# Moving one more low-part subtraction of the scatter tail from GpSimd to VectorE, with the TensorE waits of the scatter adjusted

A Trainium2 kernel in raw Bass, reviewed for correctness before it was run.

## The reference

~~~python
import numpy as np
import jax
import jax.numpy as jnp
def _softmax(x, axis=-1):
    return jax.nn.softmax(x, axis=axis)
def _gelu(x):
    return jax.nn.gelu(x, approximate=True)
def _silu(x):
    return jax.nn.silu(x)
def _sigmoid(x):
    return jax.nn.sigmoid(x)
def _layernorm(x, axis=-1, eps=1e-05):
    m = jnp.mean(x, axis=axis, keepdims=True)
    v = jnp.var(x, axis=axis, keepdims=True)
    return (x - m) / jnp.sqrt(v + eps)
def _scatter_add(tgt, idx, src, axis=0):
    return tgt.at[idx].add(src)
def _segment_sum(src, seg, n):
    return jax.ops.segment_sum(src, seg, n)
kernel_name = 'mk_gnn_preln_d2_gnn_r32_d6fd5d'
def setup_inputs(seed: int=0):
    np.random.seed(seed)
    _w = jnp.asarray
    def _rec_inputs():
        import jax
        import jax.numpy as jnp
        _gk = jax.random.key(seed)
        x = -0.0002928 + 1 * jax.random.normal(jax.random.fold_in(_gk, 1), (256, 512), jnp.float32)
        _s = jax.random.randint(jax.random.fold_in(_gk, 2), (2048,), 0, 256, jnp.int32)
        _d = jax.random.randint(jax.random.fold_in(_gk, 3), (2048,), 0, 256, jnp.int32)
        _loop = jnp.arange(256, dtype=jnp.int32)
        src = jnp.concatenate([_s, _d, _loop])
        dst = jnp.concatenate([_d, _s, _loop])
        _o = jnp.argsort(dst, stable=True)
        src = src[_o]
        dst = dst[_o]
        edge_attr_20 = 0.000389844 + 1.00025 * jax.random.normal(jax.random.fold_in(_gk, 12), (4352, 20), jnp.float32)
        edge_attr_4 = -0.00185629 + 0.998788 * jax.random.normal(jax.random.fold_in(_gk, 13), (4352, 4), jnp.float32)
        edge_weight = jax.random.uniform(jax.random.fold_in(_gk, 15), (4352,), jnp.float32, 0.0, 0.999993)
        return (x, src, dst, edge_attr_20, edge_attr_4, edge_weight)
    x, src, dst, edge_attr_20, edge_attr_4, edge_weight = _rec_inputs()
    def _L0_gnn_setup():
        import jax, jax.numpy as jnp
        import numpy as np
        N_NODES = 256
        N_EDGES = 8192
        D_IN = 512
        D_OUT = 512
        key = jax.random.key(seed)
        k1, k2, k3 = jax.random.split(key, 3)
        x = jax.random.normal(k1, (N_NODES, D_IN), dtype=jnp.float32)
        edge_index = jax.random.randint(k2, (2, N_EDGES), 0, N_NODES, dtype=jnp.int64)
        weight = jax.random.normal(k3, (D_IN, D_OUT), dtype=jnp.float32)
        bias = jnp.zeros((D_OUT,), dtype=jnp.float32)
        return {'x': x, 'edge_index': edge_index, 'weight': weight, 'bias': bias}
    _L0_gnn_all = _L0_gnn_setup()
    _L0_gnn_in = {k: v for k, v in _L0_gnn_all.items() if k in ('weight', 'bias')}
    del _L0_gnn_all
    def _L1_gnn_setup():
        import jax, jax.numpy as jnp
        import numpy as np
        import math
        B = 128
        F = 32
        R = 20
        N = 512
        E = 8192
        LOG2 = 0.6931471805599453
        IS2 = 1.0 / math.sqrt(2.0)
        IS3 = 1.0 / math.sqrt(3.0)
        IS6 = 1.0 / math.sqrt(6.0)
        def ssp(x):
            return jax.nn.softplus(x) - LOG2
        key = jax.random.key(seed)
        ks = jax.random.split(key, 14)
        return dict(x=jax.random.normal(ks[0], (N, 4 * B), jnp.float32), idx_i=jax.random.randint(ks[1], (E,), 0, N), idx_j=jax.random.randint(ks[2], (E,), 0, N), f_ij=jax.random.normal(ks[3], (E, R), jnp.float32), rcut_ij=jax.random.uniform(ks[4], (E,), jnp.float32), Yr_ij=jax.random.normal(ks[5], (E, 4), jnp.float32), w_in2f_s=jax.random.normal(ks[6], (B, F), jnp.float32), w_in2f_v=jax.random.normal(ks[7], (B, F), jnp.float32), W1=jax.random.normal(ks[8], (R, F), jnp.float32) / math.sqrt(R), b1=jnp.zeros((F,), jnp.float32), W2=jax.random.normal(ks[9], (F, 6 * F), jnp.float32) / math.sqrt(F), b2=jnp.zeros((6 * F,), jnp.float32), w_f2o1_s=jax.random.normal(ks[10], (2 * F, B), jnp.float32), w_f2o1_v=jax.random.normal(ks[11], (2 * F, B), jnp.float32), w_f2o2_s=jax.random.normal(ks[12], (B, B), jnp.float32), w_f2o2_v=jax.random.normal(ks[13], (B, B), jnp.float32))
    _L1_gnn_all = _L1_gnn_setup()
    _L1_gnn_in = {k: v for k, v in _L1_gnn_all.items() if k in ('w_in2f_s', 'w_in2f_v', 'W1', 'b1', 'W2', 'b2', 'w_f2o1_s', 'w_f2o1_v', 'w_f2o2_s', 'w_f2o2_v')}
    del _L1_gnn_all
    return {'x': x, 'src': src, 'dst': dst, 'edge_attr_20': edge_attr_20, 'edge_attr_4': edge_attr_4, 'edge_weight': edge_weight, 'L0_gnn_weight': _L0_gnn_in['weight'], 'L0_gnn_bias': _L0_gnn_in['bias'], 'L1_gnn_w_in2f_s': _L1_gnn_in['w_in2f_s'], 'L1_gnn_w_in2f_v': _L1_gnn_in['w_in2f_v'], 'L1_gnn_W1': _L1_gnn_in['W1'], 'L1_gnn_b1': _L1_gnn_in['b1'], 'L1_gnn_W2': _L1_gnn_in['W2'], 'L1_gnn_b2': _L1_gnn_in['b2'], 'L1_gnn_w_f2o1_s': _L1_gnn_in['w_f2o1_s'], 'L1_gnn_w_f2o1_v': _L1_gnn_in['w_f2o1_v'], 'L1_gnn_w_f2o2_s': _L1_gnn_in['w_f2o2_s'], 'L1_gnn_w_f2o2_v': _L1_gnn_in['w_f2o2_v']}
def reference(x, src, dst, edge_attr_20, edge_attr_4, edge_weight, L0_gnn_weight, L0_gnn_bias, L1_gnn_w_in2f_s, L1_gnn_w_in2f_v, L1_gnn_W1, L1_gnn_b1, L1_gnn_W2, L1_gnn_b2, L1_gnn_w_f2o1_s, L1_gnn_w_f2o1_v, L1_gnn_w_f2o2_s, L1_gnn_w_f2o2_v):
    import jax
    import jax.numpy as jnp
    def _L0_gnn_ref(x, edge_index, weight, bias):
        import jax, jax.numpy as jnp
        import numpy as np
        N_NODES = 256
        N_EDGES = 8192
        D_IN = 512
        D_OUT = 512
        n = x.shape[0]
        adj = jnp.zeros((n, n), dtype=x.dtype)
        adj = adj.at[edge_index[0], edge_index[1]].set(1.0)
        adj = adj.at[edge_index[1], edge_index[0]].set(1.0)
        adj = adj + jnp.eye(n, dtype=x.dtype)
        deg = jnp.sum(adj, axis=1)
        dinv = 1.0 / jnp.sqrt(deg)
        adj = adj * dinv[:, None] * dinv[None, :]
        return adj @ (x @ weight) + bias
    def _L1_gnn_ref(x, idx_i, idx_j, f_ij, rcut_ij, Yr_ij, w_in2f_s, w_in2f_v, W1, b1, W2, b2, w_f2o1_s, w_f2o1_v, w_f2o2_s, w_f2o2_v):
        import jax, jax.numpy as jnp
        import numpy as np
        import math
        B = 128
        F = 32
        R = 20
        N = 512
        E = 8192
        LOG2 = 0.6931471805599453
        IS2 = 1.0 / math.sqrt(2.0)
        IS3 = 1.0 / math.sqrt(3.0)
        IS6 = 1.0 / math.sqrt(6.0)
        def ssp(x):
            return jax.nn.softplus(x) - LOG2
        n = x.shape[0]
        xs = x[:, :B]
        xv = x[:, B:].reshape(n, B, 3)
        hs = xs @ w_in2f_s / math.sqrt(B)
        hv = jnp.einsum('nbc,bf->nfc', xv, w_in2f_v) / math.sqrt(B)
        s = hs[idx_j]
        v = hv[idx_j]
        ys = Yr_ij[:, 0]
        yv = Yr_ij[:, 1:4]
        t_s1 = s * ys[:, None]
        t_s2 = jnp.einsum('efc,ec->ef', v, yv) * IS3
        t_v1 = s[:, :, None] * yv[:, None, :]
        t_v2 = v * ys[:, None, None]
        t_pv = jnp.cross(v, yv[:, None, :]) * IS2
        ax, ay, az = (v[..., 0], v[..., 1], v[..., 2])
        bx, by, bz = (yv[:, None, 0:1], yv[:, None, 1:2], yv[:, None, 2:3])
        bx, by, bz = (bx[..., 0], by[..., 0], bz[..., 0])
        t_q = jnp.stack([(ax * by + ay * bx) * IS2, (ay * bz + az * by) * IS2, (2.0 * az * bz - ax * bx - ay * by) * IS6, (ax * bz + az * bx) * IS2, (ax * bx - ay * by) * IS2], axis=-1)
        h = ssp(f_ij @ W1 + b1)
        Wij = (h @ W2 + b2) * rcut_ij[:, None]
        Wf = Wij.reshape(-1, F, 6)
        edge = jnp.concatenate([(t_s1 * Wf[..., 0])[..., None], (t_s2 * Wf[..., 1])[..., None], t_v1 * Wf[..., 2:3], t_v2 * Wf[..., 3:4], t_pv * Wf[..., 4:5], t_q * Wf[..., 5:6]], axis=-1)
        agg = jax.ops.segment_sum(edge.reshape(edge.shape[0], -1), idx_i, num_segments=n).reshape(n, F, 16)
        s_in = jnp.concatenate([agg[..., 0], agg[..., 1]], axis=1)
        v_in = jnp.concatenate([agg[..., 2:5], agg[..., 5:8]], axis=1)
        os1 = s_in @ w_f2o1_s / math.sqrt(2 * F)
        ov1 = jnp.einsum('nmc,mb->nbc', v_in, w_f2o1_v) / math.sqrt(2 * F)
        os1 = ssp(os1)
        os2 = os1 @ w_f2o2_s / math.sqrt(B)
        ov2 = jnp.einsum('nbc,bd->ndc', ov1, w_f2o2_v) / math.sqrt(B)
        return jnp.concatenate([os2, ov2.reshape(n, -1)], axis=-1)
    edge_index = jnp.stack([src, dst])
    h = jnp.maximum(_layernorm(x, axis=-1), 0.0)
    x = x + _L0_gnn_ref(h, edge_index, L0_gnn_weight, L0_gnn_bias)
    h = jnp.maximum(_layernorm(x, axis=-1), 0.0)
    x = x + _L1_gnn_ref(h, src, dst, edge_attr_20, edge_weight, edge_attr_4, L1_gnn_w_in2f_s, L1_gnn_w_in2f_v, L1_gnn_W1, L1_gnn_b1, L1_gnn_W2, L1_gnn_b2, L1_gnn_w_f2o1_s, L1_gnn_w_f2o1_v, L1_gnn_w_f2o2_s, L1_gnn_w_f2o2_v)
    return x
_drawn_inputs = setup_inputs
def setup_inputs(seed=0):
    import zlib
    import numpy as np
    out = dict(_drawn_inputs(seed))
    spreads = {'L0_gnn_bias': (0.0, 0.75), 'L1_gnn_b1': (0.0, 0.8), 'L1_gnn_b2': (0.0, 0.464)}
    factors = {}
    for name, (base, spread) in spreads.items():
        noise = np.random.default_rng([zlib.crc32(name.encode()), seed]).standard_normal(out[name].shape)
        drawn = base * np.exp(spread * noise) if base else spread * noise
        out[name] = jnp.asarray(drawn.astype(out[name].dtype))
    for name, factor in factors.items():
        out[name] = (out[name] * factor).astype(out[name].dtype)
    return out
~~~

## The kernel before

This version passed the check below.

~~~python
import concourse.bass as bass
from concourse import mybir
from contextlib import ExitStack
def gnn_preln_kernel(nc, x, idx, dst_row, f_t, yr, w0, bias0, w1, w2, b2, w_in, w_o1s, w_o1vt, w_o2s, w_o2v,
                     iota_eye, ident_iota, out):
    fp32 = mybir.dt.float32
    fp32r = mybir.dt.float32r
    bf16 = mybir.dt.bfloat16
    i32 = mybir.dt.int32
    ALU = mybir.AluOpType
    ACT = mybir.ActivationFunctionType
    P = 128
    N, D = x.shape
    NH = N // P
    KD = D // P
    T = idx.shape[1] // 2
    E = T * P
    TG = 4
    NG = (T + TG - 1) // TG
    F = w1.shape[1] // TG
    B = w_in.shape[0]
    C = 4 * F
    S = 8
    KF = f_t.shape[0]
    RG = 3
    RW = 4
    POOL_FILTERS = (0, 1, 3, 4)
    LATE = NG - 1
    WARM = 11
    PT = T - 8
    LN_EPS = 1e-5
    IS3 = 3.0 ** -0.5
    SB = B ** -0.5
    SF = (2 * F) ** -0.5
    def tiles(g):
        return min(TG, T - TG * g)
    ctx = ExitStack()
    with ctx:
        def sb(name, shape, dt=fp32):
            return ctx.enter_context(nc.sbuf_tensor(name, shape, dt))
        def sem(name):
            return ctx.enter_context(nc.semaphore(name))
        x_sb = sb("x_sb", [P, NH, D])
        idx_sb = sb("idx_sb", [P, 2 * T], i32)
        dst_bc = sb("dst_bc", [P, E], i32)
        f_sb = sb("f_sb", [KF, NG * P])
        yr_sb = sb("yr_sb", [P, T, 5])
        w0_sb = sb("w0_sb", [P, KD, D])
        b0_sb = sb("b0_sb", [P, D])
        w1_sb = sb("w1_sb", [KF, P])
        w2_sb = sb("w2_sb", [P, 2 * P])
        w2_hi = sb("w2_hi", [P, 2 * P], fp32r)
        w2_lo = sb("w2_lo", [P, 2 * P], fp32r)
        b2_sb = sb("b2_sb", [96, P])
        win_sb = sb("win_sb", [B, 2 * F])
        o1s_sb = sb("o1s_sb", [2 * F, B])
        o1vt_sb = sb("o1vt_sb", [B, P])
        o2s_sb = sb("o2s_sb", [B, B])
        o2v_sb = sb("o2v_sb", [B, B])
        id_iota = sb("id_iota", [P, P + NH])
        id_sb, iota_c = id_iota[:, 0:P], id_iota[:, P:P + NH]
        ie_sb = sb("ie_sb", [P, 1 + NH, N], bf16)
        iota_r, eye_sb = ie_sb[:, 0, :], ie_sb[:, 1:1 + NH, :]
        idf = sb("idf", [P, 2 * T])
        idb = sb("idb", [P, P], bf16)
        dst_b = sb("dst_b", [P, E], bf16)
        Os = sb("Os", [P, T, N], bf16)
        onehot_dst = sb("onehot_dst", [P, T * N], bf16)
        Od = onehot_dst[:, :].rearrange("p (t n) -> p t n", t=T)
        OdT = onehot_dst[:, :].rearrange("p (a e) -> p a e", a=NH)
        OsR = sb("OsR", [P, RG, TG, N], fp32r)
        st6 = sb("st6", [P, NH, 6])
        mv1 = sb("mv1", [P, NH, 2])
        h1 = sb("h1", [P, NH, D])
        h1T = sb("h1T", [P, NH, KD, P])
        xb = sb("xb", [P, NH, D])
        ve = sb("ve", [P, NH])
        neghalf = sb("neghalf", [P, 2 * NH])
        CI = sb("CI", [P, NH, N], bf16)
        A = sb("A", [P, NH, N], fp32r)
        deg = sb("deg", [P, 2 * NH])
        scales = sb("scales", [P, 2 * NH])
        dinv, s1 = scales[:, 0:NH], scales[:, NH:2 * NH]
        hW_hi = sb("hW_hi", [P, NH, D], fp32r)
        hW_lo = sb("hW_lo", [P, NH, D], fp32r)
        x1 = sb("x1", [P, NH, D])
        xsum = sb("xsum", [P, NH])
        sq = sb("sq", [P, NH])
        h2, h2T = h1, h1T
        ve2 = sb("ve2", [P, NH])
        s2 = sb("s2", [P, NH])
        Hr = sb("Hr", [P, NH, C])
        Hp = [sb(f"Hp{i}", [P, NH, C], bf16) for i in range(3)]
        za = sb("za", [P, NG * P])
        hX = sb("hX", [P, NG * P], fp32r)
        hY = sb("hY", [P, NG * P], fp32r)
        ones = sb("ones", [96, P], bf16)
        b2r = sb("b2r", [64, P])
        b2p = sb("b2p", [96, P], bf16)
        y = sb("y", [P, T, 4])
        Wsb = w0_sb
        warmup = sb("warmup", [P, 512], bf16)
        WY = sb("WY", [P, T, S * F])
        late = dst_bc[:].bitcast(fp32)
        M = late[:, 0:RG * TG * S * F].rearrange("p (o b t n) -> p o b t n", o=RG, b=2, t=TG)
        tmp = late[:, RG * TG * S * F:RG * TG * (S + 3) * F].rearrange("p (o t n) -> p o t n", o=RG, t=TG)
        Mh = sb("Mh", [P, RG, 2, TG, 4 * F], fp32r)
        Ml = sb("Ml", [P, RG, 2, TG, 4 * F], fp32r)
        aggT = sb("aggT", [P, 2, N])
        wc_sb = sb("wc_sb", [P, B])
        ta, te, te2, os1T = (za[:, i * N:(i + 1) * N] for i in range(4))
        o_sb = x_sb
        warm = sb("warm", [P, 1])
        bank = [ctx.enter_context(nc.psum_tensor(f"bank{i}", [P, 512], fp32)) for i in range(8)]
        bT = bank[2][:, :].bitcast(bf16)
        (d_x, d_idx, d_dst, d_f, d_yr, d_w0, d_b0, d_w1, d_w2, d_b2, d_win, d_o1s, d_o1v, d_o2s, d_o2v, d_id,
         d_ie, d_out) = [sem("dma_" + n) for n in
                         "x idx dst f yr w0 b0 w1 w2 b2 win o1s o1v o2s o2v id ie out".split()]
        names = ("half warmup idf idb st mv1 ve h1 tp1 h1T hW onehot onehot_p adj CI CT A degve scales hW_hi hW_lo L0 xb x1 "
                 "h2 tp2 h2T0 h2T1 sq ve2 s2 H Hp0 Hr Hp1 Hp2 z zabs zexp zln hT hhi hXlo hYlo w2hi w2lo ones b2r b2p W Wsb y WYp WYd dstb OdT "
                 "OsR G prod part MA MB MhA MhB MlA MlB MlA_late MlB_late scat scatA aggA aggT wc wcs o1 os1 ta te tl rl os1T fin os2 ov o")
        q = {n: sem("s_" + n) for n in names.split()}
        zb = (bank[2], bank[3], bank[7])
        gbank = (bank[0], bank[1], bank[7])
        def weighted(g):
            own = [i for i in range(NG) if (i in POOL_FILTERS) == (g in POOL_FILTERS)]
            return q["WYp" if g in POOL_FILTERS else "WYd"], own.index(g) + 1
        def weight_filters(eng, wait_ge, g):
            t0, n = TG * g, tiles(g)
            w = Wsb[:, g % RW, 0:n * P].rearrange("p (t k f) -> p t k f", t=n, k=4)
            wy = WY[:, t0:t0 + n, :].rearrange("p t (k f) -> p t k f", k=S)
            yv = y[:, t0:t0 + n, 1:4].unsqueeze(3).broadcast_to((P, n, 3, F))
            y0 = y[:, t0:t0 + n, 0:1].unsqueeze(3).broadcast_to((P, n, 2, F))
            wait_ge(q["Wsb"], g + 1)
            wait_ge(q["y"], 1)
            eng.tensor_tensor(wy[:, :, 0:8:4, :], w[:, :, 0:2, :], y0, ALU.mult)
            eng.tensor_tensor(wy[:, :, 1:4, :], w[:, :, 2:3, :].broadcast_to((P, n, 3, F)), yv, ALU.mult)
            eng.tensor_tensor(wy[:, :, 5:8, :], w[:, :, 3:4, :].broadcast_to((P, n, 3, F)), yv,
                              ALU.mult).then_inc(weighted(g)[0], 1)
        block = ctx.enter_context(nc.Block())
        @block.sync
        def _(sp):
            sp.dma_start(idx_sb[:], idx).then_inc(d_idx, 16)
            sp.dma_start(w1_sb[:], w1).then_inc(d_w1, 16)
            sp.dma_start(x_sb[:, :, :], x.rearrange("(a p) d -> p a d", p=P)).then_inc(d_x, 16)
            sp.dma_start(w0_sb[:, :, :], w0.rearrange("(k p) n -> p k n", p=P)).then_inc(d_w0, 16)
            sp.dma_start(b0_sb[:], bias0.broadcast_to((P, D))).then_inc(d_b0, 16)
            sp.dma_start(win_sb[:], w_in).then_inc(d_win, 16)
            sp.dma_start(o1s_sb[:], w_o1s).then_inc(d_o1s, 16)
            sp.dma_start(dst_bc[:], dst_row.broadcast_to((P, E))).then_inc(d_dst, 16)
            sp.dma_start(o1vt_sb[:], w_o1vt).then_inc(d_o1v, 16)
            sp.dma_start(o2s_sb[:], w_o2s).then_inc(d_o2s, 16)
            sp.dma_start(o2v_sb[:], w_o2v).then_inc(d_o2v, 16)
            for a in range(NH):
                sp.wait_ge(q["ov"], a + 1)
                sp.dma_start(out[a * P:(a + 1) * P, B:], o_sb[:, a, B:]).then_inc(d_out, 16)
            sp.wait_ge(d_out, 16 * (NH + 1))
        @block.scalar
        def _(act):
            act.dma_start(ie_sb[:, :, :], iota_eye).then_inc(d_ie, 16)
            act.dma_start(f_sb[:], f_t).then_inc(d_f, 16)
            act.dma_start(id_iota[:], ident_iota).then_inc(d_id, 16)
            act.dma_start(w2_sb[:], w2).then_inc(d_w2, 16)
            act.dma_start(b2_sb[:], b2).then_inc(d_b2, 16)
            act.dma_start(yr_sb[:, :, :], yr).then_inc(d_yr, 16)
            nc.scalar.preload_act_table_set("natural_log_exp_and_others")
            def absolute(c):
                lo, hi = 512 * c, min(512 * (c + 1), NG * P)
                act.wait_ge(q["z"], c + 1)
                nc.scalar.activation(za[:, lo:hi], zb[c][:, 0:hi - lo], ACT.Abs).then_inc(q["zabs"], 1)
            absolute(0)
            for a in range(NH):
                act.wait_ge(q["tp1"], a + 1)
                nc.scalar.activation(h1T[:, a, :, :], bank[(6, 1)[a]][:, :], ACT.Copy).then_inc(q["h1T"], 1)
            absolute(1)
            absolute(2)
            act.wait_ge(d_w2, 16)
            nc.scalar.activation(w2_hi[:], w2_sb[:], ACT.Copy).then_inc(q["w2hi"], 1)
            act.wait_ge(q["zabs"], 3)
            nc.scalar.activation(za[:], za[:], ACT.Exp, scale=-1.0).then_inc(q["zexp"], 1)
            act.wait_ge(q["zexp"], 1)
            act.wait_ge(q["half"], 1)
            nc.scalar.activation(za[:], za[:], ACT.Ln, bias=warm[:, 0:1], scale=0.5).then_inc(q["zln"], 1)
            act.wait_ge(q["hT"], 3)
            nc.scalar.activation(hX[0:64, :], za[0:64, :], ACT.Copy).then_inc(q["hhi"], 1)
            nc.scalar.activation(hY[64:128, :], za[64:128, :], ACT.Copy).then_inc(q["hhi"], 1)
            act.wait_ge(d_dst, 16)
            nc.scalar.activation(dst_b[:], dst_bc[:], ACT.Copy).then_inc(q["dstb"], 1)
            def scatter_onehots(g):
                t0, n = TG * g, tiles(g)
                act.wait_ge(q["onehot"], 2 * min(t0 + n, PT))
                if t0 + n > PT:
                    act.wait_ge(q["onehot_p"], 2 * (t0 + n - PT))
                if g >= RG:
                    act.wait_ge(q["scat"], g - RG + 1)
                nc.scalar.activation(OsR[:, g % RG, 0:n, :], Os[:, t0:t0 + n, :], ACT.Copy).then_inc(q["OsR"], 1)
            scatter_onehots(0)
            scatter_onehots(1)
            def filters_out(g):
                act.wait_ge(q["W"], g + 1)
                if g == 0:
                    act.wait_ge(q["hW"], NH)
                if g >= RW:
                    act.wait_ge(*weighted(g - RW))
                n = tiles(g)
                nc.scalar.activation(Wsb[:, g % RW, 0:n * P], bank[3 - g % 2][:, 0:n * P], ACT.Copy).then_inc(q["Wsb"], 1)
            act.wait_ge(q["scales"], 1)
            for a in range(NH):
                act.wait_ge(q["hW"], a + 1)
                nc.scalar.activation(hW_hi[:, a, :], bank[a][:, :], ACT.Copy, scale=s1[:, a:a + 1]).then_inc(q["hW_hi"], 1)
            filters_out(0)
            filters_out(1)
            act.wait_ge(q["h2"], 1)
            nc.scalar.activation(za[:, 0:D], h2[:, 0, :], ACT.Square, accum_out=sq[:, 0:1]).then_inc(q["sq"], 1)
            act.wait_ge(q["tp2"], 1)
            nc.scalar.activation(h2T[:, 0, :, :], bank[6][:, :], ACT.Relu).then_inc(q["h2T0"], 1)
            act.wait_ge(q["h2"], 2)
            act.wait_ge(q["sq"], 1)
            nc.scalar.activation(za[:, 0:D], h2[:, 1, :], ACT.Square, accum_out=sq[:, 1:2]).then_inc(q["sq"], 1)
            for g in range(2, 5):
                filters_out(g)
            scatter_onehots(2)
            filters_out(5)
            for g in range(NG):
                n = tiles(g)
                o = g % RG
                act.wait_ge(q["MB"], g + 1)
                if g >= RG:
                    act.wait_ge(q["scat"], g - RG + 1)
                nc.scalar.activation(Mh[:, o, 1, 0:n, :], M[:, o, 1, 0:n, :], ACT.Copy).then_inc(q["MhB"], 1)
                act.wait_ge(q["MA"], g + 1)
                nc.scalar.activation(Mh[:, o, 0, 0:n, :], M[:, o, 0, 0:n, :], ACT.Copy).then_inc(q["MhA"], 1)
                if g == 1:
                    act.wait_ge(q["wc"], 1)
                    nc.scalar.activation(wc_sb[:], bank[6][:, 0:B], ACT.Copy, scale=SF * SB).then_inc(q["wcs"], 1)
                if RG <= g + 1 < NG:
                    scatter_onehots(g + 1)
                if g in (0, 1, 3):
                    filters_out({0: 6, 1: 7, 3: 8}[g])
            act.wait_ge(q["scat"], NG)
            nc.scalar.activation(aggT[:, 1, :], bank[5][:, 0:N], ACT.Copy).then_inc(q["aggT"], 1)
            act.wait_ge(q["os1"], 1)
            nc.scalar.activation(ta[:], bank[2][:, 0:N], ACT.Abs, scale=SF).then_inc(q["ta"], 1)
            act.wait_ge(q["ta"], 1)
            nc.scalar.activation(te[:], ta[:], ACT.Exp, scale=-1.0).then_inc(q["te"], 1)
            act.wait_ge(q["te"], 1)
            nc.scalar.activation(ta[:], te[:], ACT.Ln, bias=warm[:, 0:1], scale=0.5).then_inc(q["tl"], 1)
            act.wait_ge(q["o"], NH)
            act.dma_start(out.rearrange("(a p) d -> p a d", p=P)[:, :, 0:B], o_sb[:, :, 0:B]).then_inc(d_out, 16)
        @block.gpsimd
        def _(pool):
            nc.gpsimd.memset(warm[:], 0.5).then_inc(q["half"], 1)
            nc.gpsimd.memset(neghalf[:], -0.5).then_inc(q["half"], 1)
            nc.gpsimd.memset(ones[:], 1.0).then_inc(q["ones"], 1)
            pool.wait_ge(d_ie, 16)
            pool.wait_ge(q["idf"], 1)
            for t in range(PT, T):
                nc.gpsimd.tensor_scalar(Os[:, t, :], iota_r, idf[:, t:t + 1], None, ALU.is_equal).then_inc(q["onehot_p"], 1)
                nc.gpsimd.tensor_scalar(Od[:, t, :], iota_r, idf[:, T + t:T + t + 1], None,
                                        ALU.is_equal).then_inc(q["onehot_p"], 1)
            pool.wait_ge(d_b2, 16)
            nc.gpsimd.tensor_copy(b2p[:], b2_sb[:]).then_inc(q["b2p"], 1)
            pool.wait_ge(q["b2p"], 1)
            nc.gpsimd.tensor_tensor(b2r[:], b2_sb[0:64, :], b2p[0:64, :], ALU.subtract).then_inc(q["b2r"], 1)
            pool.wait_ge(q["b2r"], 1)
            nc.gpsimd.tensor_copy(b2p[0:64, :], b2r[:]).then_inc(q["b2p"], 1)
            pool.wait_ge(q["b2p"], 2)
            nc.gpsimd.tensor_tensor(b2p[0:32, :], b2r[0:32, :], b2p[0:32, :], ALU.subtract).then_inc(q["b2p"], 1)
            pool.wait_ge(q["b2p"], 3)
            pool.wait_ge(d_b0, 16)
            pool.wait_ge(d_x, 16)
            nc.gpsimd.tensor_tensor(xb[:, :, :], x_sb[:, :, :], b0_sb[:].unsqueeze(1).broadcast_to((P, NH, D)),
                                    ALU.add).then_inc(q["xb"], 1)
            pool.wait_ge(q["degve"], 1)
            pool.wait_ge(q["half"], 2)
            nc.gpsimd.tensor_tensor(scales[:], deg[:], neghalf[:], ALU.pow).then_inc(q["scales"], 1)
            pool.wait_ge(d_yr, 16)
            nc.gpsimd.tensor_tensor(y[:, :, :], yr_sb[:, :, 0:4], yr_sb[:, :, 4:5].broadcast_to((P, T, 4)),
                                    ALU.mult).then_inc(q["y"], 1)
            weight_filters(nc.gpsimd, pool.wait_ge, 0)
            pool.wait_ge(q["sq"], NH)
            nc.gpsimd.tensor_scalar(ve2[:], sq[:], B / D, LN_EPS * D * D * B, ALU.mult, ALU.add).then_inc(q["ve2"], 1)
            pool.wait_ge(q["ve2"], 1)
            nc.gpsimd.tensor_tensor(s2[:], ve2[:], neghalf[:, 0:NH], ALU.pow).then_inc(q["s2"], 1)
            weight_filters(nc.gpsimd, pool.wait_ge, 1)
            weight_filters(nc.gpsimd, pool.wait_ge, 3)
            weight_filters(nc.gpsimd, pool.wait_ge, 4)
            for g in range(LATE):
                n = tiles(g)
                o = g % RG
                pool.wait_ge(q["MhB"], g + 1)
                if g >= RG:
                    pool.wait_ge(q["scat"], g - RG + 1)
                nc.gpsimd.tensor_tensor(Ml[:, o, 1, 0:n, :], M[:, o, 1, 0:n, :], Mh[:, o, 1, 0:n, :].bitcast(fp32),
                                        ALU.subtract).then_inc(q["MlB"], 1)
                pool.wait_ge(q["MhA"], g + 1)
                nc.gpsimd.tensor_tensor(Ml[:, o, 0, 0:n, :], M[:, o, 0, 0:n, :], Mh[:, o, 0, 0:n, :].bitcast(fp32),
                                        ALU.subtract).then_inc(q["MlA"], 1)
        @block.vector
        def _(dve):
            def onehots(t0, t1):
                for t in range(t0, t1):
                    nc.vector.tensor_scalar(Os[:, t, :], iota_r, idf[:, t:t + 1], None, ALU.is_equal).then_inc(q["onehot"], 1)
                    nc.vector.tensor_scalar(Od[:, t, :], iota_r, idf[:, T + t:T + t + 1], None,
                                            ALU.is_equal).then_inc(q["onehot"], 1)
            nc.vector.memset(warmup[:], 0.0).then_inc(q["warmup"], 1)
            dve.wait_ge(d_idx, 16)
            nc.vector.tensor_copy(idf[:], idx_sb[:]).then_inc(q["idf"], 1)
            dve.wait_ge(q["idf"], 1)
            dve.wait_ge(d_ie, 16)
            onehots(0, 6)
            dve.wait_ge(d_x, 16)
            for a in range(NH):
                nc.vector.bn_stats(st6[:, a, :], x_sb[:, a, :]).then_inc(q["st"], 1)
                dve.wait_ge(q["st"], a + 1)
                nc.vector.bn_aggr(mv1[:, a, :], st6[:, a, :]).then_inc(q["mv1"], 1)
                dve.wait_ge(q["mv1"], a + 1)
                nc.vector.tensor_scalar(h1[:, a, :], x_sb[:, a, :], mv1[:, a, 0:1], 0.0, ALU.subtract,
                                        ALU.max).then_inc(q["h1"], 1)
            nc.vector.tensor_scalar(ve[:], mv1[:, :, 1], LN_EPS, None, ALU.add).then_inc(q["ve"], 1)
            onehots(6, 16)
            dve.wait_ge(d_id, 16)
            nc.vector.tensor_copy(idb[:], id_sb).then_inc(q["idb"], 1)
            dve.wait_ge(q["w2hi"], 1)
            nc.vector.tensor_tensor(w2_lo[:], w2_sb[:], w2_hi[:].bitcast(fp32), ALU.subtract).then_inc(q["w2lo"], 1)
            dve.wait_ge(d_o1s, 16)
            nc.vector.tensor_scalar(o1s_sb[F:2 * F, :], o1s_sb[F:2 * F, :], IS3, None, ALU.mult).then_inc(q["o1"], 1)
            dve.wait_ge(q["zln"], 1)
            for c in range(3):
                lo, hi = 512 * c, min(512 * (c + 1), NG * P)
                nc.vector.scalar_tensor_tensor(za[:, lo:hi], zb[c][:, 0:hi - lo], 0.0, za[:, lo:hi],
                                               ALU.max, ALU.add).then_inc(q["hT"], 1)
            onehots(16, PT)
            dve.wait_ge(q["hhi"], 1)
            nc.vector.tensor_tensor(hX[64:128, :], za[0:64, :], hX[0:64, :].bitcast(fp32), ALU.subtract).then_inc(q["hXlo"], 1)
            dve.wait_ge(q["adj"], 1)
            for a in range(NH):
                nc.vector.scalar_tensor_tensor(CI[:, a, :], bank[4 + a][:, 0:N], 1.0, eye_sb[:, a, :], ALU.min,
                                               ALU.add).then_inc(q["CI"], 1)
            dve.wait_ge(q["CT"], 1)
            for a in range(NH):
                dve.wait_ge(q["CI"], a + 1)
                nc.vector.scalar_tensor_tensor(A[:, a, :], bT[:, a * N:(a + 1) * N], 0.0, CI[:, a, :], ALU.add,
                                               ALU.max, accum_out=deg[:, a:a + 1]).then_inc(q["A"], 1)
            dve.wait_ge(q["A"], NH)
            dve.wait_ge(q["ve"], 1)
            nc.vector.tensor_tensor(deg[:, NH:2 * NH], deg[:, 0:NH], ve[:], ALU.mult).then_inc(q["degve"], 1)
            def node_onehots(a, c):
                lo, hi = c * E // 2, (c + 1) * E // 2
                nc.vector.tensor_scalar(OdT[:, a, lo:hi], dst_b[:, lo:hi], iota_c[:, a:a + 1], None,
                                        ALU.is_equal).then_inc(q["OdT"], 1)
            dve.wait_ge(q["hhi"], 2)
            nc.vector.tensor_tensor(hY[0:64, :], za[64:128, :], hY[64:128, :].bitcast(fp32),
                                    ALU.subtract).then_inc(q["hYlo"], 1)
            dve.wait_ge(q["dstb"], 1)
            node_onehots(0, 0)
            for a in range(NH):
                dve.wait_ge(q["hW_hi"], a + 1)
                nc.vector.scalar_tensor_tensor(hW_lo[:, a, :], bank[a][:, :], s1[:, a:a + 1],
                                               hW_hi[:, a, :].bitcast(fp32), ALU.mult, ALU.subtract).then_inc(q["hW_lo"], 1)
            node_onehots(1, 0)
            dve.wait_ge(q["xb"], 1)
            for a in range(NH):
                dve.wait_ge(q["L0"], a + 1)
                nc.vector.scalar_tensor_tensor(x1[:, a, :], bank[4 + a][:, :], dinv[:, a:a + 1], xb[:, a, :], ALU.mult,
                                               ALU.add, accum_out=xsum[:, a:a + 1]).then_inc(q["x1"], 1)
                dve.wait_ge(q["x1"], a + 1)
                nc.vector.tensor_scalar(h2[:, a, :], x1[:, a, :], float(D), xsum[:, a:a + 1], ALU.mult,
                                        ALU.subtract).then_inc(q["h2"], 1)
            node_onehots(0, 1)
            dve.wait_ge(q["tp2"], 2)
            nc.vector.tensor_scalar(h2T[:, 1, :, :], bank[7][:, :].rearrange("p (k n) -> p k n", k=KD), 0.0, None,
                                    ALU.max).then_inc(q["h2T1"], 1)
            dve.wait_ge(q["s2"], 1)
            for a in range(NH):
                dve.wait_ge(q["H"], a + 1)
                nc.vector.tensor_scalar(Hp[0][:, a, :], bank[6 + a][:, 0:C], s2[:, a:a + 1], None,
                                        ALU.mult).then_inc(q["Hp0"], 1)
                if a == 0:
                    node_onehots(1, 1)
            for a in range(NH):
                dve.wait_ge(q["Hp0"], a + 1)
                nc.vector.scalar_tensor_tensor(Hr[:, a, :], bank[6 + a][:, 0:C], s2[:, a:a + 1], Hp[0][:, a, :], ALU.mult,
                                               ALU.subtract).then_inc(q["Hr"], 1)
            for a in range(NH):
                dve.wait_ge(q["Hr"], a + 1)
                nc.vector.tensor_copy(Hp[1][:, a, :], Hr[:, a, :]).then_inc(q["Hp1"], 1)
            for a in range(NH):
                dve.wait_ge(q["Hp1"], a + 1)
                nc.vector.tensor_tensor(Hp[2][:, a, :], Hr[:, a, :], Hp[1][:, a, :], ALU.subtract).then_inc(q["Hp2"], 1)
            weight_filters(nc.vector, dve.wait_ge, 2)
            for g in range(NG):
                t0, n, o = TG * g, tiles(g), g % RG
                G = gbank[o][:, 0:n * C].rearrange("p (t c f) -> p t c f", t=n, c=4)
                wy = WY[:, t0:t0 + n, :].rearrange("p t (k f) -> p t k f", k=S)
                mA, mB = (M[:, o, b, 0:n, :].rearrange("p t (k f) -> p t k f", k=4) for b in range(2))
                tc = tmp[:, o, 0:n, :].rearrange("p t (c f) -> p t c f", c=3)
                dve.wait_ge(q["G"], g + 1)
                dve.wait_ge(*weighted(g))
                if g >= RG:
                    dve.wait_ge(q["MlA"], g - RG + 1)
                sn = G[:, :, 0:1, :]
                nc.vector.tensor_tensor(mB[:, :, 0:4:2, :], sn.broadcast_to((P, n, 2, F)), wy[:, :, 2:4, :], ALU.mult)
                nc.vector.tensor_tensor(mB[:, :, 1:4:2, :], G[:, :, 2:4, :], wy[:, :, 4:5, :].broadcast_to((P, n, 2, F)),
                                        ALU.mult).then_inc(q["MB"], 1)
                nc.vector.tensor_tensor(tc, G[:, :, 1:4, :], wy[:, :, 5:8, :], ALU.mult).then_inc(q["part"], 1)
                nc.vector.tensor_tensor(mA[:, :, 0:4:2, :], sn.broadcast_to((P, n, 2, F)), wy[:, :, 0:2, :], ALU.mult)
                nc.vector.tensor_tensor(mA[:, :, 3, :], G[:, :, 1, :], wy[:, :, 4, :], ALU.mult).then_inc(q["prod"], 1)
                dve.wait_ge(q["part"], g + 1)
                nc.vector.tensor_reduce(mA[:, :, 1, :], tc.rearrange("p t c f -> p t f c"), mybir.AxisListType.X,
                                        ALU.add).then_inc(q["MA"], 1)
                if 1 <= g <= 4:
                    weight_filters(nc.vector, dve.wait_ge, g + 4)
            for b, high, low in ((0, "MhA", "MlA_late"), (1, "MhB", "MlB_late")):
                o, n = LATE % RG, tiles(LATE)
                dve.wait_ge(q[high], LATE + 1)
                nc.vector.tensor_tensor(Ml[:, o, b, 0:n, :], M[:, o, b, 0:n, :], Mh[:, o, b, 0:n, :].bitcast(fp32),
                                        ALU.subtract).then_inc(q[low], 1)
            dve.wait_ge(q["scatA"], 1)
            nc.vector.tensor_copy(aggT[:, 0, :], bank[4][:, 0:N]).then_inc(q["aggA"], 1)
            dve.wait_ge(q["ta"], 1)
            nc.vector.tensor_scalar(te2[:], bank[2][:, 0:N], SF, 0.0, ALU.mult, ALU.max).then_inc(q["rl"], 1)
            for a in range(NH):
                dve.wait_ge(q["fin"], a + 1)
                ov = o_sb[:, a, B:].rearrange("p (d c) -> p c d", c=3)
                xv = x1[:, a, B:].rearrange("p (d c) -> p c d", c=3)
                xz = bank[a][:, 0:2 * B].rearrange("p (c d) -> p c d", c=2)
                nc.vector.tensor_tensor(ov[:, 0:3:2, :], xz, xv[:, 0:3:2, :], ALU.add)
                nc.vector.tensor_tensor(ov[:, 1, :], bank[6 + a][:, 0:B], xv[:, 1, :], ALU.add).then_inc(q["ov"], 1)
                if a == 0:
                    dve.wait_ge(q["tl"], 1)
                    dve.wait_ge(q["rl"], 1)
                    nc.vector.tensor_tensor(os1T[:], te2[:], ta[:], ALU.add).then_inc(q["os1T"], 1)
            for a in range(NH):
                dve.wait_ge(q["os2"], a + 1)
                nc.vector.scalar_tensor_tensor(o_sb[:, a, 0:B], bank[2 + a][:, 0:B], SB, x1[:, a, 0:B], ALU.mult,
                                               ALU.add).then_inc(q["o"], 1)
        @block.tensor
        def _(pe):
            pe.wait_ge(q["warmup"], 1)
            for _ in range(WARM):
                nc.tensor.matmul(bank[0][:, :], warmup[:, 0:P], warmup[:], start=True, stop=True)
            pe.wait_ge(d_f, 16)
            pe.wait_ge(d_w1, 16)
            def hidden(c):
                lo, hi = 512 * c, min(512 * (c + 1), NG * P)
                nc.tensor.matmul(zb[c][:, 0:hi - lo], w1_sb[:], f_sb[:, lo:hi], start=True, stop=True).then_inc(q["z"], 1)
            def adjacency(ts):
                for t in ts:
                    if t < PT:
                        pe.wait_ge(q["onehot"], 2 * t + 2)
                    else:
                        pe.wait_ge(q["onehot_p"], 2 * (t - PT) + 2)
                    for a in range(NH):
                        last = nc.tensor.matmul(bank[4 + a][:, 0:N], Os[:, t, a * P:(a + 1) * P], Od[:, t, :],
                                                start=(t == 0), stop=(t == PT - 1))
                if t == PT - 1:
                    last.then_inc(q["adj"], 1)
            hidden(0)
            hidden(1)
            pe.wait_ge(d_id, 16)
            for a in range(NH):
                pe.wait_ge(q["h1"], a + 1)
                for k in range(KD):
                    last = nc.tensor.transpose(bank[(6, 1)[a]][:, k * P:(k + 1) * P], h1[:, a, k * P:(k + 1) * P], id_sb)
                last.then_inc(q["tp1"], 1)
                if a == 0:
                    adjacency(range(0, 3))
            hidden(2)
            pe.wait_ge(d_w0, 16)
            def first_layer(a, k0, k1):
                pe.wait_ge(q["h1T"], a + 1)
                for k in range(k0, k1):
                    last = nc.tensor.matmul(bank[a][:, :], h1T[:, a, k, :], w0_sb[:, k, :], start=(k == 0), stop=(k == KD - 1))
                if k1 == KD:
                    last.then_inc(q["hW"], 1)
            def filters(g):
                n = tiles(g)
                if g == 0:
                    pe.wait_ge(q["hXlo"], 1)
                    pe.wait_ge(q["hYlo"], 1)
                    pe.wait_ge(q["w2lo"], 1)
                    pe.wait_ge(q["b2p"], 3)
                    pe.wait_ge(q["ones"], 1)
                if g == 1:
                    pe.wait_ge(q["A"], NH)
                if g >= 2:
                    pe.wait_ge(q["Wsb"], g - 1)
                ps = bank[3 - g % 2][:, 0:n * P]
                nc.tensor.matmul(ps, ones[:], b2p[:].unsqueeze(1).broadcast_to((96, n, P)), start=True, stop=False)
                for i, stack in enumerate((hX, hY)[0:n // 2]):
                    for part in (w2_hi, w2_lo):
                        last = nc.tensor.matmul(ps[:, 2 * P * i:2 * P * (i + 1)], stack[:, g * P:(g + 1) * P], part[:],
                                                start=False, stop=(2 * i + 2 == n and part is w2_lo))
                last.then_inc(q["W"], 1)
            first_layer(0, 0, KD)
            adjacency([*range(3, 6), *range(PT, T - 3), *range(6, 16), T - 3, T - 2, *range(16, 22), T - 1,
                       *range(22, PT)])
            first_layer(1, 0, 1)
            pe.wait_ge(q["idb"], 1)
            pe.wait_ge(q["CI"], NH)
            for a in range(NH):
                for b in range(NH):
                    last = nc.tensor.transpose(bT[:, a * N + b * P:a * N + (b + 1) * P], CI[:, b, a * P:(a + 1) * P], idb[:])
            last.then_inc(q["CT"], 1)
            first_layer(1, 1, KD)
            filters(0)
            for p, (part, ready) in enumerate(((hW_hi, "hW_hi"), (hW_lo, "hW_lo"))):
                for b in range(NH):
                    pe.wait_ge(q[ready], b + 1)
                    for a in range(NH):
                        last = nc.tensor.matmul(bank[4 + a][:, :], A[:, b, a * P:(a + 1) * P], part[:, b, :],
                                                start=(b == 0 and p == 0), stop=(b == NH - 1 and p == 1))
                        if b == NH - 1 and p == 1:
                            last.then_inc(q["L0"], 1)
            filters(1)
            filters(2)
            def transposes(a):
                pe.wait_ge(q["h2"], a + 1)
                for k in range(4):
                    src = h2[:, a, 0:B] if k == 0 else h2[:, a, B:].rearrange("p (b c) -> p c b", c=3)[:, k - 1, :]
                    last = nc.tensor.transpose(bank[6 + a][:, k * P:(k + 1) * P], src, id_sb)
                last.then_inc(q["tp2"], 1)
            def node_channels(a):
                pe.wait_ge(q[("h2T0", "h2T1")[a]], 1)
                for k in range(4):
                    w = win_sb[:, 0:F] if k == 0 else win_sb[:, F:2 * F]
                    last = nc.tensor.matmul(bank[6 + a][:, k * F:(k + 1) * F], h2T[:, a, k, :], w, start=True, stop=True)
                last.then_inc(q["H"], 1)
            transposes(0)
            filters(3)
            transposes(1)
            pe.wait_ge(d_win, 16)
            node_channels(0)
            node_channels(1)
            filters(4)
            filters(5)
            def gather(g):
                if g == 0:
                    pe.wait_ge(q["OdT"], NH)
                    pe.wait_ge(q["Hp2"], NH)
                if (TG * g + tiles(g)) * P > E // 2:
                    pe.wait_ge(q["OdT"], 2 * NH)
                if g >= RG:
                    pe.wait_ge(q["prod"], g - RG + 1)
                for j in range(tiles(g)):
                    t = TG * g + j
                    for a in range(NH):
                        for i in range(3):
                            last = nc.tensor.matmul(gbank[g % RG][:, j * C:(j + 1) * C], OdT[:, a, t * P:(t + 1) * P],
                                                    Hp[i][:, a, :], start=(a == 0 and i == 0), stop=(a == NH - 1 and i == 2))
                last.then_inc(q["G"], 1)
            def scatter(g):
                pe.wait_ge(q["OsR"], g + 1)
                for b in (1, 0) if g < LATE else (0, 1):
                    if g < LATE:
                        pe.wait_ge(q[("MlA", "MlB")[b]], g + 1)
                    else:
                        pe.wait_ge(q[("MlA_late", "MlB_late")[b]], 1)
                    for j in range(tiles(g)):
                        t = TG * g + j
                        for part in (Mh, Ml):
                            last = nc.tensor.matmul(bank[4 + b][:, 0:N], part[:, g % RG, b, j, :], OsR[:, g % RG, j, :],
                                                    start=(t == 0 and part is Mh), stop=(t == T - 1 and part is Ml))
                    if g == LATE and b == 0:
                        last.then_inc(q["scatA"], 1)
                last.then_inc(q["scat"], 1)
            LAG = 2
            for g in range(NG + LAG):
                if g < NG:
                    gather(g)
                    if g in (0, 1, 3):
                        filters({0: 6, 1: 7, 3: 8}[g])
                if g == LAG:
                    pe.wait_ge(d_o1v, 16)
                    pe.wait_ge(d_o2v, 16)
                    nc.tensor.matmul(bank[6][:, 0:B], o1vt_sb[:], o2v_sb[:], start=True, stop=True).then_inc(q["wc"], 1)
                if g >= LAG:
                    scatter(g - LAG)
            pe.wait_ge(q["aggA"], 1)
            pe.wait_ge(q["o1"], 1)
            nc.tensor.matmul(bank[2][:, 0:N], o1s_sb[:], aggT[0:64, 0, :], start=True, stop=True).then_inc(q["os1"], 1)
            pe.wait_ge(q["aggT"], 1)
            pe.wait_ge(q["wcs"], 1)
            pe.wait_ge(d_o2s, 16)
            for a in range(NH):
                n = slice(a * P, (a + 1) * P)
                nc.tensor.matmul(bank[a][:, 0:B], aggT[64:128, 0, n], wc_sb[64:128, :], start=True, stop=True)
                nc.tensor.matmul(bank[a][:, B:2 * B], aggT[64:128, 1, n], wc_sb[64:128, :], start=True, stop=True)
                nc.tensor.matmul(bank[6 + a][:, 0:B], aggT[0:64, 1, n], wc_sb[0:64, :], start=True,
                                 stop=True).then_inc(q["fin"], 1)
            pe.wait_ge(q["os1T"], 1)
            for a in range(NH):
                n = slice(a * P, (a + 1) * P)
                nc.tensor.matmul(bank[2 + a][:, 0:B], os1T[:, n], o2s_sb[:], start=True, stop=True).then_inc(q["os2"], 1)
def kernel(x, src, dst, edge_attr_20, edge_attr_4, edge_weight, L0_gnn_weight, L0_gnn_bias, L1_gnn_w_in2f_s,
           L1_gnn_w_in2f_v, L1_gnn_W1, L1_gnn_b1, L1_gnn_W2, L1_gnn_b2, L1_gnn_w_f2o1_s, L1_gnn_w_f2o1_v,
           L1_gnn_w_f2o2_s, L1_gnn_w_f2o2_v):
    import ml_dtypes
    import numpy as np
    import concourse.bacc as bacc
    from concourse.bass_utils import run_bass_kernel_spmd
    g = {k: np.asarray(v) for k, v in locals().items() if isinstance(v, object) and hasattr(v, "shape")}
    P, TG = 128, 4
    E, R = g["edge_attr_20"].shape
    F = g["L1_gnn_W1"].shape[1]
    T = E // P
    NG = -(-T // TG)
    N = g["x"].shape[0]
    def edges_on_partitions(a):
        return np.ascontiguousarray(np.moveaxis(a.reshape(T, P, *a.shape[1:]), 0, 1))
    f = np.zeros((TG, R + 1, NG, P), np.float32)
    tiled = g["edge_attr_20"].reshape(T, P, R)
    for t in range(T):
        f[t % TG, :R, t // TG] = tiled[t].T
    f[:, R] = 1.0
    w1 = np.zeros((TG, R + 1, TG, F), np.float32)
    w2 = np.zeros((2, 2, F, 2, 4, F), np.float32)
    order = [0, 3, 2, 1]
    w2k = g["L1_gnn_W2"].reshape(F, F, 6).transpose(0, 2, 1)[:, order]
    b2k = g["L1_gnn_b2"].reshape(F, 6).T[order].reshape(-1)
    for j in range(TG):
        w1[j, :R, j] = g["L1_gnn_W1"]
        w1[j, R, j] = g["L1_gnn_b1"]
        w2[:, j % 2, :, j % 2] = w2k
    b2 = np.zeros((96, 4 * F), np.float32)
    b2[0::32] = b2k
    bf = ml_dtypes.bfloat16
    iota_eye = np.zeros((P, 1 + N // P, N), bf)
    iota_eye[:, 0] = np.arange(N)
    for a in range(N // P):
        iota_eye[:, 1 + a, a * P:(a + 1) * P] = np.eye(P, dtype=bf)
    o1v_t = np.ascontiguousarray(g["L1_gnn_w_f2o1_v"].T)
    arrays = {
        "x": g["x"],
        "idx": np.concatenate([edges_on_partitions(g["src"]), edges_on_partitions(g["dst"])], 1),
        "dst_row": g["dst"].reshape(1, E),
        "f_t": f.reshape(TG * (R + 1), NG * P),
        "yr": np.concatenate([edges_on_partitions(g["edge_attr_4"]), edges_on_partitions(g["edge_weight"])[..., None]], 2),
        "w0": g["L0_gnn_weight"],
        "bias0": g["L0_gnn_bias"].reshape(1, -1),
        "w1": w1.reshape(TG * (R + 1), TG * F),
        "w2": w2.reshape(4 * F, 8 * F),
        "b2": b2,
        "w_in": np.concatenate([g["L1_gnn_w_in2f_s"], g["L1_gnn_w_in2f_v"]], 1),
        "w_o1s": g["L1_gnn_w_f2o1_s"],
        "w_o1vt": np.concatenate([o1v_t, o1v_t], 1),
        "w_o2s": g["L1_gnn_w_f2o2_s"],
        "w_o2v": g["L1_gnn_w_f2o2_v"],
        "iota_eye": iota_eye,
        "ident_iota": np.concatenate([np.eye(P, dtype=np.float32), np.arange(N, dtype=np.float32).reshape(N // P, P).T], 1),
    }
    arrays = {k: np.ascontiguousarray(v) for k, v in arrays.items()}
    nc = bacc.Bacc("TRN2", target_bir_lowering=False, num_devices=1)
    args = [nc.dram_tensor(k, v.shape, mybir.dt.from_np(v.dtype), kind="ExternalInput").ap() for k, v in arrays.items()]
    out = nc.dram_tensor("out", g["x"].shape, mybir.dt.float32, kind="ExternalOutput").ap()
    gnn_preln_kernel(nc, *args, out)
    r = run_bass_kernel_spmd(nc, [arrays], core_ids=[0])
    return r.results[0]["out"]
~~~

## The change

The scatter needs the messages split into a high part `Mh` and a low part `Ml`, and GpSimd computes most of the low parts. To shorten the tail, the A half of the second-to-last group moves from GpSimd to VectorE, which is free once its message loop ends. VectorE signals its late halves on `MlA_late` and `MlB_late`. The scatter on TensorE selects the early or late semaphore, and the count to wait for, from the group and half.

~~~diff
--- before.py
+++ after.py
@@ -292,11 +292,12 @@
                 if g >= RG:
                     pool.wait_ge(q["scat"], g - RG + 1)
                 nc.gpsimd.tensor_tensor(Ml[:, o, 1, 0:n, :], M[:, o, 1, 0:n, :], Mh[:, o, 1, 0:n, :].bitcast(fp32),
                                         ALU.subtract).then_inc(q["MlB"], 1)
-                pool.wait_ge(q["MhA"], g + 1)
-                nc.gpsimd.tensor_tensor(Ml[:, o, 0, 0:n, :], M[:, o, 0, 0:n, :], Mh[:, o, 0, 0:n, :].bitcast(fp32),
-                                        ALU.subtract).then_inc(q["MlA"], 1)
+                if g < LATE - 1:
+                    pool.wait_ge(q["MhA"], g + 1)
+                    nc.gpsimd.tensor_tensor(Ml[:, o, 0, 0:n, :], M[:, o, 0, 0:n, :], Mh[:, o, 0, 0:n, :].bitcast(fp32),
+                                            ALU.subtract).then_inc(q["MlA"], 1)
         @block.vector
         def _(dve):
             def onehots(t0, t1):
                 for t in range(t0, t1):
@@ -410,11 +411,11 @@
                 nc.vector.tensor_reduce(mA[:, :, 1, :], tc.rearrange("p t c f -> p t f c"), mybir.AxisListType.X,
                                         ALU.add).then_inc(q["MA"], 1)
                 if 1 <= g <= 4:
                     weight_filters(nc.vector, dve.wait_ge, g + 4)
-            for b, high, low in ((0, "MhA", "MlA_late"), (1, "MhB", "MlB_late")):
-                o, n = LATE % RG, tiles(LATE)
-                dve.wait_ge(q[high], LATE + 1)
+            for g, b, high, low in ((LATE - 1, 0, "MhA", "MlA_late"), (LATE, 0, "MhA", "MlA_late"), (LATE, 1, "MhB", "MlB_late")):
+                o, n = g % RG, tiles(g)
+                dve.wait_ge(q[high], g + 1)
                 nc.vector.tensor_tensor(Ml[:, o, b, 0:n, :], M[:, o, b, 0:n, :], Mh[:, o, b, 0:n, :].bitcast(fp32),
                                         ALU.subtract).then_inc(q[low], 1)
             dve.wait_ge(q["scatA"], 1)
             nc.vector.tensor_copy(aggT[:, 0, :], bank[4][:, 0:N]).then_inc(q["aggA"], 1)
@@ -552,12 +553,12 @@
                 last.then_inc(q["G"], 1)
             def scatter(g):
                 pe.wait_ge(q["OsR"], g + 1)
                 for b in (1, 0) if g < LATE else (0, 1):
-                    if g < LATE:
+                    if g + b < LATE:
                         pe.wait_ge(q[("MlA", "MlB")[b]], g + 1)
                     else:
-                        pe.wait_ge(q[("MlA_late", "MlB_late")[b]], 1)
+                        pe.wait_ge(q[("MlA_late", "MlB_late")[b]], g + b - LATE + 1)
                     for j in range(tiles(g)):
                         t = TG * g + j
                         for part in (Mh, Ml):
                             last = nc.tensor.matmul(bank[4 + b][:, 0:N], part[:, g % RG, b, j, :], OsR[:, g % RG, j, :],
~~~

## The check

The check is the build for the chip, then a run in the instruction-level simulator with its race detector on. The run must end, and the outputs must be finite and agree with the reference within bounds. The ways it can end:

A. it passes
B. a data race: two accesses to the same memory (SBUF, PSUM or DRAM) that nothing orders, a PSUM bank conflict among them
C. a semaphore race: a wait that different increments can meet, or an increment or clear that is not ordered with a wait and can change what the wait sees
D. deadlock or hang: instructions wait on each other for ever, whether the build finds the cycle, the simulator stops, or the run times out
E. NaN or inf turns up in an output or on the way
F. wrong values: finite, but they differ from the reference by more than the check allows
G. a read of memory that was never written or still holds another tile's data, or an access out of bounds
H. the build refuses the kernel: no space, an operand or instruction that the hardware rules do not allow, or a check of the builder such as low-precision accumulation
I. the chip stops the program with an error

## The review, before the run

The numbers are E = 4352, T = 34, TG = 4, NG = 9, LATE = 8 and RG = 3. Group 8 has two tiles and group 7 has four. In the scatter b = 0 is half A and b = 1 is half B.

**Increments after the change**
- `MlB`: GpSimd, g = 0..7, 8 in all.
- `MlA`: GpSimd under `if g < LATE - 1`, g = 0..6, 7 in all.
- `MlA_late`: VectorE for (7, A) and (8, A), 2 in all.
- `MlB_late`: VectorE for (8, B), 1 in all.

**Waits in `scatter`**

The early branch is taken when `g + b < LATE`; otherwise the count is `g + b - LATE + 1`.
- g ≤ 6, either half: g + b ≤ 7, so the waits are `MlA` or `MlB` ≥ g + 1, at most 7. These are met.
- g = 7, B (runs first): 7 + 1 = 8, so the wait is `MlB_late` ≥ 1. The producer of this half is GpSimd, which signals `MlB` ≥ 8.
- g = 7, A: 7 < 8, so the wait is `MlA` ≥ 8. Only 7 increments exist; VectorE signals this half on `MlA_late`.
- g = 8, A: `MlA_late` ≥ 1. That count belongs to (7, A); (8, A) is the second increment.
- g = 8, B: `MlB_late` ≥ 2. Only 1 increment exists.

The half that moved is A, but the expression moves B forward. A test of the form `g - b < LATE - 1` would match the producers. This is the place that deserves the least trust.

**What happens first in the run**

TensorE reaches `scatter(7)` half B. `OsR` ≥ 8 is reachable, because `scatter_onehots(7)` needs `scat` ≥ 5. `MlB_late` ≥ 1 is also reachable: VectorE's third late operation needs `MhB` ≥ 9, and ScalarE gives that after `MB` ≥ 9 and `scat` ≥ 6. Neither depends on `scatter(7)`, so TensorE passes and reads `Ml[:, 1, 1, 0:4, :]`.

GpSimd writes those bytes in trip g = 7 and signals only `MlB` = 8, for which nobody waits. TensorE's last knowledge of GpSimd is `MlA` ≥ 7, the operation just before that write. VectorE knows GpSimd only up to `MlA` ≥ 6, and ScalarE waits on nothing that GpSimd signals after that write. No indirect path orders the write and the read. Slot 1 still holds group 4's low part if the read comes early, so NaN would not show. This is a data race whichever side happens to win.

The next wait, `MlA` ≥ 8, can never be met. TensorE stops there, `scat` stays at 7, and ScalarE, VectorE and the output DMAs hang. The hang is certain if the run gets that far. The racing accesses precede it in program order, and a detector that checks accesses as they execute stops on them. The remaining doubt is whether races are reported during the run or only after it ends.

**Checked and safe**
- VectorE's write of `Ml[:, 1, 0]` for g = 7 against `scatter(4)`: it waits `MhA` ≥ 8, and ScalarE took `scat` ≥ 5 before that.
- VectorE's reads of `M` and `Mh` for (7, A): `MhA` ≥ 8 follows `MA` ≥ 8, and no later group reuses slot 1.
- Reuse of `M`: the largest wait is `MlA` ≥ 6 at g = 8, within the 7 increments. GpSimd's B subtraction of a trip precedes its A, so `MlA` covers both reads.
- GpSimd's B and VectorE's A write disjoint halves of `Ml`.
- Shapes: `n = tiles(g)` gives 4 and 2 for the late operations.
- dtypes and the `bitcast` are those of the earlier code. PSUM banks and start/stop flags are untouched.
- Numerics: the same subtraction on another engine.

Chances: A 0.01, B 0.54, C 0.02, D 0.41, E 0.00, F 0.01, G 0.01, H 0.00, I 0.00.

Forecast: B

## The result

The version failed with a data race.

~~~text
RaceCondition: Single-core race (core 0)
READ(Ml) without proper synchronization with prior op WRITE(Ml) which is Pool instruction #60, but this READ is only synchronized with Pool instructions through #59.
Prior Instruction I-314 :  PL TensorTensor wait:S[s_scat]>=5 out=[dt.float32r@Ml_set+1536:[[3072, 128], [1, 512]]] in=[dt.float32@dst_bc_set+1536:[[4352, 128], [1, 512]], dt.float32@Mh_set+1536:[[3072, 128], [1, 512]]] op=AluOpType.subtract  update:S[s_MlB]++1
Current Instruction I-1178 :  PE Matmult out=[dt.float32@bank5_set:[[512, 128], [1, 256]]] in=[dt.float32r@OsR_set+1024:[[3072, 128], [1, 256]], dt.float32r@Ml_set+1536:[[3072, 128], [1, 128]]] start_tensor_calc=False stop_tensor_calc=False tile_size=(128, 128) tile_position=(0, 0) 
~~~

## Why

The fault is the new selection in `scatter`: `if g + b < LATE:` with the late count `g + b - LATE + 1`. Half A is b = 0 and half B is b = 1. The change moved half A of group 7 to VectorE, but adding `b` sends half B of group 7 to the late branch and leaves half A on the early one.

The producers, with LATE = 8, are these:
- `MlA`: GpSimd, groups 0 to 6, 7 increments.
- `MlB`: GpSimd, groups 0 to 7, 8 increments.
- `MlA_late`: VectorE, groups 7 and 8, 2 increments.
- `MlB_late`: VectorE, group 8, 1 increment.

The four low-part waits for groups 7 and 8, in code order, are `MlB_late` ≥ 1 for (7, B), `MlA` ≥ 8 for (7, A), `MlA_late` ≥ 1 for (8, A) and `MlB_late` ≥ 2 for (8, B). None of the four names both the semaphore and the count with which its producer signals.

The message identifies the first. Per partition a slot of `Ml` holds 2 · 4 · 128 = 1024 elements and a half holds 512, so offset 1536 is slot 1, half B. Slot 1 serves groups 1, 4 and 7. The write waits for `S[s_scat]>=5`, and g - RG + 1 = 5 gives g = 7. The read is 128 elements wide at the start of that half, goes to `bank5` (4 + b with b = 1), and uses `OsR` from 1024, which is slot 1, tile j = 0. It belongs to trip 7, because the reads of trips 1 and 4 come before the write through `scat`.

The write signals `MlB`, reaching 8, and no wait asks for 8. TensorE's newest news of GpSimd is `MlA` ≥ 7 from `scatter(6)`, the subtraction just before the write. `MlB_late` ≥ 1 adds nothing, since VectorE's last wait on GpSimd's low parts is `MlA` ≥ 6. This agrees with "only synchronized with Pool instructions through #59" against #60. The `Mh` matmul before this read is ordered, because VectorE waited for `MhB` ≥ 9 before raising `MlB_late`.

The race is the first of two consequences. Next in `scatter(7)` TensorE waits for `MlA` ≥ 8. GpSimd gives only 7 and no other line raises that semaphore, so the run would stop there (not run).

No repair is shown. A small one is in `scatter` alone (not run): test `if g - b < LATE - 1:` and wait in the late branch for `g - b - LATE + 2`.
- (7, B): 6 < 7, so `MlB` ≥ 8.
- (7, A): `MlA_late` ≥ 1.
- (8, A): `MlA_late` ≥ 2.
- (8, B): `MlB_late` ≥ 1.

Each wait then names its own producer and a count that producer reaches. That restores the missing order rather than quieting the detector, and it removes the impossible wait as well.

The GpSimd guard `if g < LATE - 1:` and VectorE's three-entry loop agree with each other and need no change.

The evidence does not settle whether the bytes read were stale in this run: the tool objects to the missing order, not to a value. No run shows the hang or the repaired code.

## On a chip

Yes: by the code, the wait for `MlA` ≥ 8 has only 7 increments to meet it, so TensorE would stop in `scatter(7)` and the kernel would hang (not run). The read before it would be unordered there too, since the Trainium skill's architecture overview says engines synchronize only through semaphores; whether it would really fetch group 4's low part depends on timing that nothing shown measures.

## The review in hindsight

The review was right. The deciding step was listing the increments of the four semaphores and evaluating `g + b < LATE` for each group and half. That led to "The half that moved is A, but the expression moves B forward."

It then closed the indirect paths: "TensorE's last knowledge of GpSimd is `MlA` ≥ 7, the operation just before that write." The tool's "#59" against "#60" says the same. It also predicted the operand, `Ml[:, 1, 1, 0:4, :]`, whose offset is the reported 1536.

Choosing between B and D rested on code order: the racing read precedes the wait that cannot be met. The doubt it left was when the detector reports. The result shows the race as the failure, which fits a report made before the run could hang. No real flaw shows in its steps.

## What to carry to other kernels

When work moves from one engine to another, tabulate each semaphore's increments by producer, then evaluate every consumer's condition and count at the boundary trips, for each half separately. A wait that is met can still be the wrong wait: where the increment is on a compute instruction, as here, it orders the reader behind the raising engine's compute up to that increment and whatever that engine had itself waited for by then, not behind another engine's work that it had not waited for. Two halves swapped in such an index can give a race and a hang together, and code order suggests which shows first.
